# A change to a kernel

A Trainium2 kernel in raw Bass. Each change is traced through the code before it is run; then its result is given, and at the end why.

## The inputs

From the reference program:

~~~python
kernel_name = 'mk_macaron_d4_jaxref_r8_7e680e'
~~~

The reference program's inputs, by name, type and shape:

~~~text
L0_attn_x: float32 [4, 1024, 128]
L0_attn_Wq: float32 [128, 128]
L0_attn_Wk: float32 [128, 128]
L0_attn_Wv: float32 [128, 128]
L0_attn_Wfc: float32 [128, 128]
L0_ffn_router_w: float32 [8, 128]
L0_ffn_w1: float32 [8, 512, 128]
L0_ffn_b1: float32 [8, 512]
L0_ffn_w2: float32 [8, 128, 512]
L0_ffn_b2: float32 [8, 128]
L1_attn_w_qkv: float32 [128, 384]
L1_attn_w_out: float32 [128, 128]
L1_attn_b_out: float32 [128]
L1_ffn_w_gate: int32 [384, 128]
L1_ffn_w_up: int32 [384, 128]
L1_ffn_w_down: int32 [128, 384]
L2_attn_Wq: float32 [128, 128]
L2_attn_bq: float32 [128]
L2_attn_Wk: float32 [128, 128]
L2_attn_bk: float32 [128]
L2_attn_Wv: float32 [128, 128]
L2_attn_bv: float32 [128]
L2_attn_gamma: float32 []
L2_ffn_router_w: float32 [128, 8]
L2_ffn_router_b: float32 [8]
L2_ffn_w1: float32 [8, 128, 512]
L2_ffn_b1: float32 [8, 512]
L2_ffn_w2: float32 [8, 512, 128]
L2_ffn_b2: float32 [8, 128]
L3_attn_time_maa_x: float32 [128]
L3_attn_time_maa_w: float32 [128]
L3_attn_time_maa_k: float32 [128]
L3_attn_time_maa_v: float32 [128]
L3_attn_time_maa_r: float32 [128]
L3_attn_time_maa_g: float32 [128]
L3_attn_time_maa_w1: float32 [128, 160]
L3_attn_time_maa_w2: float32 [5, 32, 128]
L3_attn_time_decay: float32 [128]
L3_attn_time_decay_w1: float32 [128, 64]
L3_attn_time_decay_w2: float32 [64, 128]
L3_attn_time_faaaa: float32 [16, 8]
L3_attn_W_r: float32 [128, 128]
L3_attn_W_k: float32 [128, 128]
L3_attn_W_v: float32 [128, 128]
L3_attn_W_g: float32 [128, 128]
L3_attn_W_o: float32 [128, 128]
L3_attn_ln_gamma: float32 [128]
L3_attn_ln_beta: float32 [128]
L3_ffn_W_r: float32 [128, 128]
L3_ffn_W_k: float32 [128, 128]
L3_ffn_W_v: float32 [128, 128]
L3_ffn_mu_r: float32 [128]
L3_ffn_mu_k: float32 [128]
~~~

## The kernel

This version passes the check below. Parts that the changes do not touch are left out, as marked.

~~~python
from contextlib import ExitStack
import numpy as np
import concourse.bass as bass
import concourse.mybir as mybir
F32 = mybir.dt.float32
BF16 = mybir.dt.bfloat16
I32 = mybir.dt.int32
U32 = mybir.dt.uint32
ALU = mybir.AluOpType
ACT = mybir.ActivationFunctionType
AX = mybir.AxisListType
P = 128
B, S, D = 4, 1024, 128
T = B * S
CH = 512
# ... lines 16 to 32 left out
def need(eng, sem, count):
    if isinstance(count, int) and count <= 0:
        return
    eng.wait_ge(sem, count)
# ... lines 37 to 66 left out
def open_net(nc, st, ins):
    n = Net()
    n.ins = ins
    def sb(name, shape, dt=F32):
        return st.enter_context(nc.sbuf_tensor(name, shape, dt))
# ... lines 72 to 109 left out
class Norm:
    def __init__(self, nc, st, net, tag, dest, route, across=False, settled=False, joint=False, deep=False):
        self.across, self.settled, self.joint = across, settled, joint
        def sb(name, shape, dt=F32):
            return st.enter_context(nc.sbuf_tensor(f"{tag}_norm_{name}", shape, dt))
# ... lines 115 to 138 left out
        if route:
            self.own_route = sem("dve_route_step")
            self.lg, self.eq, self.one1, self.one2, self.lg2, self.mask, self.at = (
                sb(k, [P, TPC, E]) for k in ("logits", "equal", "one_hot1", "one_hot2", "logits2", "mask", "at"))
# ... lines 143 to 158 left out
    def view(self, t, c, width=D):
        if self.across:
            return t[:].rearrange("p (b n d) -> p b n d", b=B, d=width)[:, :, bass.ds(c, 1), :].rearrange(
# ... lines 162 to 167 left out
    def tile_at(self, c, i):
        return i * (NTT // B) + c if self.across else c * TPC + i
    def view3(self, t, c):
        if self.across:
            return t.rearrange("p (b n) r -> p b n r", b=B)[:, :, c, :]
# ... lines 173 to 220 left out
        ins = self.nc.scalar.activation(rows[:, i, :], x[:, i, :], ACT.Identity,
                                        bias=self.small(self.shifts, c)[:, i:i + 1],
                                        scale=self.rstd_at(c)[:, i:i + 1])
# ... lines 224 to 271 left out
    def place(self, dve, c):
# ... lines 273 to 279 left out
        own.then(nc.vector.tensor_tensor(self.at[:], self.rbank[:, P:P + TPC * E].rearrange("p (t e) -> p t e", e=E),
                                         region0, ALU.add))
        own.wait()
        own.then(nc.vector.tensor_tensor(self.rows2[:, :, 0, :], self.at[:], self.one1[:], ALU.mult))
        own.then(nc.vector.tensor_tensor(self.rows2[:, :, 1, :], self.at[:], self.one2[:], ALU.mult))
# ... lines 285 to 377 left out
    def turn(self, pe, c):
# ... lines 379 to 382 left out
        for i in range(TPC):
            s = slice(i * P, (i + 1) * P)
# ... lines 385 to 456 left out
def every_sequence(body):
    for b in range(B):
# ... lines 459 to 467 left out
    ins = net.ins
    return [(net.w1, ins[layer + "_w1"]), (net.bs, ins[layer + "_bs"]), (net.w2, ins[layer + "_w2"])]
def load_stage(nc, net, router):
    ins = net.ins
# ... lines 472 to 580 left out
def moe_stage(nc, net, tag, layer, func, dest):
    with Scope(nc) as st:
# ... lines 583 to 688 left out
        def _(dve):
            def bias(i, at):
                need(dve, hs_ready, i - 1)
                dve.wait_ge(hid_ready, i + 1)
                b1 = bcast(biases[:, bass.ds(at, FC)].rearrange("p (f a) -> p f a", a=1), [P, FC, P])
# ... lines 694 to 698 left out
            def prepare_y(i, at):
# ... lines 700 to 704 left out
                nc.vector.tensor_scalar(gb[:, i % 2, :], biases[:, bass.ds(at + FC, D)], gate_of(i), None,
# ... lines 706 to 718 left out
            at = {}
            for s in range(SLOTS + 2):
                if s < SLOTS:
                    if s % GROUP == 0:
                        at[s // GROUP] = slot_values(dve, net.slot_b, s, (E - 1) * BCOLS)
                    bias(s, at[s // GROUP][s % GROUP])
                if 1 <= s <= SLOTS:
                    prepare_y(s - 1, at[(s - 1) // GROUP][(s - 1) % GROUP])
# ... lines 727 to 746 left out
H = 16
HD = D // H
class Part:
    def __init__(self, nc, st, tag):
        self.nc, self.st, self.tag = nc, st, tag
    def sb(self, name, shape, dt=F32):
        return self.st.enter_context(self.nc.sbuf_tensor(f"{self.tag}_{name}", shape, dt))
# ... lines 754 to 783 left out
def head_mix_stage(nc, net, tag, src, dest, router):
    with Scope(nc) as st:
# ... lines 786 to 801 left out
        def coming(n, step):
            c, i = divmod(n, TPC)
# ... lines 804 to 817 left out
        def _(pe):
# ... lines 819 to 840 left out
            def turn_mixed(c):
# ... lines 842 to 844 left out
                for i in range(TPC):
                    s = slice(i * P, (i + 1) * P)
                    ins = nc.tensor.transpose(y_bank[:, s], mixed_tiles[:, c % 2, s], net.ident[:])
                ins.then_inc(mix_turned, 1)
            def project(c):
                pe.wait_ge(mixT_kept, c + 1)
                for i in range(TPC):
                    s = slice(i * P, (i + 1) * P)
# ... lines 853 to 856 left out
            for n in range(-3, NTT):
                c, i = divmod(n, TPC)
# ... lines 859 to 887 left out
        def _(act):
            def keep(n):
                at = D if is_summed(n) else 2 * D
                act.wait_ge(qkv_ready, n + 1)
                need(act, mixed, n - KV + 1)
                nc.scalar.activation(kv[:, n % KV, :], qkv_bank[n % 2][:, at:at + 2 * D], ACT.Copy).then_inc(kv_kept, 1)
# ... lines 894 to 908 left out
            for n in range(-3, NTT):
                c, i = divmod(n, TPC)
# ... lines 911 to 972 left out
        def _(dve):
            STEPS = 3
            chain = Chain(dve, own, 0)
            def times_keys(n):
                dve.wait_ge(kv_kept, n + 1)
                need(dve, s_ready, n - QK + 1)
                at = D if is_summed(n) else 0
                shape = [P, HD, H, H]
                q, k = grid(qkv_bank[n % 2][:, 0:D], H), grid(kv[:, n % KV, at:at + D], H)
# ... lines 982 to 998 left out
            def scale(n):
                c, i = divmod(n, TPC)
# ... lines 1001 to 1025 left out
            for n in range(-3, NTT):
                c, i = divmod(n, TPC)
# ... lines 1028 to 1244 left out
HPB = S // CH
TPB = S // P
# ... lines 1247 to 1251 left out
GROUP_ROWS = P // 2
QRING = 4
HRING = 2 * QRING
LEAD = 2
MROWS = 3
VCOL = 32
HEADS_SUMMED = 3
SUM_COLS = HEADS_SUMMED * (HD + 1)
def slot(t, h, start, rows):
    at = (h // 2 % 2) * GROUP_ROWS + start
    return t[at:at + rows, (h // 4 * 2 + h % 2) % QRING, :]
NLOADS = len(Q_RUNS) + len(K_RUNS)
def load_head(net, sp, q_parts, k_parts, b, h):
    for parts, t, runs in ((q_parts, net.Q, Q_RUNS), (k_parts, net.K, K_RUNS)):
        for at, count, p, step in runs:
            rows = parts[p:p + (count if step else 1), h * HD:(h + 1) * HD, b * S:(b + 1) * S]
            sp.dma_start(slot(t, h, at * HD, count * HD),
                         rows if step else rows.broadcast_to([count, HD, S])).then_inc(net.heads_loaded[h % HRING], 16)
def rope_stage(nc, net, tag, src, q_parts, k_parts):
    with Scope(nc) as st:
# ... lines 1272 to 1277 left out
        set_up, heads_clear, qk_ready, v_ready, turned = (
            part.sem(k) for k in ("set_up", "heads_clear", "qk_ready", "v_ready", "turned"))
# ... lines 1280 to 1282 left out
        stored = [part.sem(f"parts_stored{hf}") for hf in range(HPB)]
        block = st.block()
        def batches(eng, body):
            for c in range(NCH):
                body(c, c // HPB, c % HPB)
        @block.sync
        def _(sp):
            def body(c, b, hf):
# ... lines 1291 to 1293 left out
                        sp.dma_start(dst[p, :, c * CH:(c + 1) * CH], split[w][:, hf, p, :]).then_inc(stored[hf], 16)
                if c == HPB - 1:
                    for n in range(HPB):
                        sp.wait_ge(stored[n], 16 * 2 * NPART)
                    sp.wait_ge(heads_clear, 1)
                if c >= HPB - 1 and c - HPB + 1 < HRING - 1:
                    load_head(net, sp, q_parts, k_parts, 0, c - HPB + 1)
            batches(sp, body)
            for hf in range(HPB):
                sp.wait_ge(stored[hf], 16 * 2 * NPART * B)
        @block.tensor
        def _(pe):
            def body(c, b, hf):
                xc = src[:, c * CH:(c + 1) * CH]
                for n in range(4):
                    need(pe, turned, 2 * (c - 1) + n // 2 + 1)
                    nc.tensor.matmul(net.bank[n][:], net.L1_wqk[:, n, :], xc, start=True, stop=True).then_inc(qk_ready, 1)
                need(pe, v_kept, c)
                for i in range(TPC):
                    t = slice(i * P, (i + 1) * P)
                    ins = nc.tensor.matmul(net.bank[4][:, t], xc[:, t], net.L1_wv[:], start=True, stop=True)
                ins.then_inc(v_ready, 1)
            batches(pe, body)
        @block.scalar
        def _(act):
            def body(c, b, hf):
                need(act, stored[hf], 16 * 2 * NPART * b)
                for p in range(NPART):
                    for w in "qk":
                        act.wait_ge(part_in[w], c * NPART + p + 1)
                        nc.scalar.activation(split[w][:, hf, p, :], full[w][:, p, :], ACT.Copy).then_inc(part_out[w], 1)
                    if p == 0:
                        if c == 0:
                            act.wait_ge(set_up, 1)
                        act.wait_ge(v_ready, c + 1)
                        v = net.v1[:].rearrange("p t (h e) -> p t h e", e=HD + 1)[:, c * TPC:(c + 1) * TPC, :, 0:HD]
                        nc.scalar.activation(v, net.bank[4][:].rearrange("p (t h d) -> p t h d", h=H, d=HD),
                                             ACT.Copy).then_inc(v_kept, 1)
            batches(act, body)
        def rest(eng, c, w, p, hf):
            eng.wait_ge(part_in[w], c * NPART + p)
            eng.wait_ge(part_out[w], c * NPART + p)
        @block.gpsimd
        def _(pool):
            nc.gpsimd.memset(net.v1[:], 1.0).then_inc(set_up, 1)
            nc.gpsimd.memset(net.K[:], 1.0)
            nc.gpsimd.memset(net.Q[:], 0.0).then_inc(heads_clear, 1)
            def body(c, b, hf):
                for p in range(1, NPART):
                    rest(pool, c, "k", p, hf)
                    nc.gpsimd.tensor_tensor(full["k"][:, p, :], full["k"][:, p - 1, :], split["k"][:, hf, p - 1, :],
                                            ALU.subtract).then_inc(part_in["k"], 1)
            batches(pool, body)
        @block.vector
        def _(dve):
            def body(c, b, hf):
                pos = slice(hf * CH, (hf + 1) * CH)
                for n, w in enumerate("qk"):
                    dve.wait_ge(qk_ready, 4 * c + 2 * n + 2)
                    nc.vector.tensor_tensor(rot[w][:], net.bank[2 * n][:], cos[:, pos], ALU.mult)
                    nc.vector.tensor_tensor(rot2[w][:], net.bank[2 * n + 1][:], sin[:, pos], ALU.mult).then_inc(turned, 1)
                    need(dve, part_out[w], NPART * c)
                    dve.wait_ge(turned, 2 * c + n + 1)
                    nc.vector.tensor_tensor(full[w][:, 0, :], rot[w][:], rot2[w][:], ALU.add).then_inc(part_in[w], 1)
                for p in range(1, NPART):
                    rest(dve, c, "q", p, hf)
                    nc.vector.tensor_tensor(full["q"][:, p, :], full["q"][:, p - 1, :], split["q"][:, hf, p - 1, :],
                                            ALU.subtract).then_inc(part_in["q"], 1)
            batches(dve, body)
def attention_stage(nc, net, tag, dest, q_parts, k_parts, router):
    with Scope(nc) as st:
        assert router is None
        norm = Norm(nc, st, net, tag, dest, False)
        part = Part(nc, st, tag)
        RING = 5
        PAIRS = TPB // 2
        AHEAD = H - 2
        NMRING = 3
        SPANS = (3, 3, 3, 3, 2, 2)
        V1 = HD + 1
# ... lines 1374 to 1379 stand in the diff
        mcols = part.sb("m_cols", [P, NMRING, MROWS, TPB], BF16)
        ident16 = part.sb("ident16", [P, P], BF16)
        mparts = part.sb("m_parts", [MCOLS, 2, P], BF16)
        rd = part.sb("rden", [P, 2, TPB, HEADS_SUMMED])
        vb = part.sb("vb", [P, H, TPB, VCOL])
        sums = part.sb("sums", [P, CH])
        pv_sel = part.sb("pv_sel", [P, HPB * SUM_COLS])
        o = part.sb("o", [P, 2, TPB, D])
        oT = part.sb("oT", [P, S])
        loaded = net.heads_loaded
        m_rows = [part.sem(f"m_rows{n}") for n in range(2)]
        experts = part.sem("experts_loaded")
        (sel_loaded, v_clear, v_ready, a_ready, a_used, nm_split, split_step, s_ready, s_used, pv_step, sums_kept,
         over_step, y_added) = (part.sem(k) for k in (
             "sel_loaded", "v_clear", "v_ready", "a_ready", "a_used", "nm_split", "split_step", "s_ready", "s_used",
             "pv_step", "sums_kept", "over_step", "y_added"))
        pv_bank = net.bank[6]
        block = st.block()
        first_of = [sum(SPANS[:g]) for g in range(len(SPANS))]
        def a_bank(n):
            return net.banks[:, 2 * (n % 2):2 * (n % 2) + 2, :]
        def s_bank(n):
            return net.bank[(4, 5, 7)[n % 3]]
        def span(h):
            g = max(g for g in range(len(SPANS)) if first_of[g] <= h)
            return g, h - first_of[g], SPANS[g]
        def opens(h):
            return span(h)[1] == 0
        def closes(h):
            g, at, size = span(h)
            return at == size - 1
        def closed(u):
            if u < 0:
                return 0
            b, h = divmod(u, H)
            return b * len(SPANS) + span(h)[0] + (1 if closes(h) else 0)
        def ahead(b, h):
            if h < H:
                return b, h
            return None if is_last(b, B) else (b + 1, h - H)
        def before(b, h):
            if h > 0:
                return b, h - 1
            return None if is_first(b) else (b - 1, H - 1)
        def chunk(b, hf):
            return b * HPB + hf
        def p_at(b, h, kt):
            return ((b * H + h) * TPB + kt) % RING
        a_place, s_place = {}, {("max", 0, 0): 0}
        for v in range(LEAD):
            for qt in range(TPB):
                a_place["row", *divmod(v, H), qt] = len(a_place)
        for u in range(UNITS):
            b, h = divmod(u, H)
            for kt in range(TPB):
                if u + LEAD < UNITS:
                    a_place["row", *divmod(u + LEAD, H), kt] = len(a_place)
                for hf in range(HPB):
                    s_place["score", b, h, kt, hf] = len(s_place)
                if kt == TURN_AT and u + 1 < UNITS:
                    s_place["max", *divmod(u + 1, H)] = len(s_place)
                if kt == GATHER_AT and u > 0 and closes((u - 1) % H):
                    a_place["sums", *divmod(u - 1, H)] = len(a_place)
                if kt == END_AT and b > 0:
                    if h in (0, 1):
                        s_place["o", b - 1, h] = len(s_place)
                    if h in (2, 3):
                        a_place["y", b - 1, h - 2] = len(a_place)
                    if h in (5, 7):
                        s_place["xn", b - 1, h // 7] = len(s_place)
        a_place["sums", B - 1, H - 1] = len(a_place)
        for hf in range(HPB):
            s_place["o", B - 1, hf] = len(s_place)
        for hf in range(HPB):
            a_place["y", B - 1, hf] = len(a_place)
        for hf in range(HPB):
            s_place["xn", B - 1, hf] = len(s_place)
        @block.sync
        def _(sp):
            def rows(b, h):
                sp.wait_ge(s_used, s_place["max", b, h] + 1)
                for n in range(MROWS):
                    dst = slot(net.Q, h, KROWS + n, 1).rearrange("r (a t) -> r a t", t=P)
                    sp.dma_start(dst, mparts[n * TPB:(n + 1) * TPB, h % 2, :]).then_inc(m_rows[h % 2], 16)
            def body(b):
                for h in range(H):
                    rows(b, h)
                    fetched = ahead(b, h + HRING - 1)
                    if fetched:
                        last = before(b, h)
                        if last:
                            sp.wait_ge(s_ready, s_place["score", *last, TPB - 1, HPB - 1] + 1)
                        load_head(net, sp, q_parts, k_parts, *fetched)
            sp.dma_start(pv_sel[:], net.ins["pv_sel"]).then_inc(sel_loaded, 16)
            weights = expert_weights(net, "L2")
            for dst, w in weights:
                sp.dma_start(dst[:], w).then_inc(experts, 16)
            every_sequence(body)
            sp.wait_ge(experts, 16 * len(weights))
            for n in range(HRING):
                sp.wait_ge(loaded[n], 16 * NLOADS * B * H // HRING)
            for n in range(2):
                sp.wait_ge(m_rows[n], 16 * MROWS * B * H // 2)
        @block.tensor
        def _(pe):
            def take_a(n):
                need(pe, a_used, n - 1)
                return a_bank(n)
            def take_s(n):
                need(pe, s_used, n - 2)
                return s_bank(n)
            def big(b, h, qt, hf):
                if qt == 0 and hf == 0:
                    pe.wait_ge(loaded[h % HRING], (b * (H // HRING) + h // HRING + 1) * 16 * NLOADS)
                n = a_place["row", b, h, qt]
                out = take_a(n) if hf == 0 else a_bank(n)
                ins = nc.tensor.matmul(out[:, hf, :], slot(net.Q, h, 0, KROWS)[:, qt * P:(qt + 1) * P],
                                       slot(net.K, h, 0, KROWS)[:, hf * CH:(hf + 1) * CH], start=True, stop=True)
                if hf == HPB - 1:
                    ins.then_inc(a_ready, 1)
            def turn(b, h):
                v = b * H + h
                out = take_s(s_place["max", b, h])
                pe.wait_ge(nm_split, v + 1)
                nc.tensor.matmul(out[0:MCOLS, 0:P], mcols[:, v % NMRING].rearrange("p n q -> p (n q)"), ident16[:],
                                 start=True, stop=True).then_inc(s_ready, 1)
            def small(b, h, kt, hf):
                if kt == 0 and hf == 0:
                    pe.wait_ge(m_rows[h % 2], (b * (H // 2) + h // 2 + 1) * 16 * MROWS)
                out = take_s(s_place["score", b, h, kt, hf])
# ... lines 1510 to 1529 stand in the diff
                    pe.wait_ge(sel_loaded, 16)
                pe.wait_ge(sums_kept, done)
                out = take_a(a_place["sums", b, h])
                W = HPB * SUM_COLS
                for i in range(TPC):
                    ins = nc.tensor.matmul(out[:, 0, i * W:(i + 1) * W], sums[:, i * P:(i + 1) * P],
                                           pv_sel[:], start=True, stop=True)
                ins.then_inc(a_ready, 1)
            def turn_o(b, hf):
                out = take_s(s_place["o", b, hf])
                pe.wait_ge(a_used, a_place["sums", b, H - 1] + 1)
                for i in range(TPC):
                    ins = nc.tensor.transpose(out[:, i * P:(i + 1) * P], o[:, b % 2, i * HPB + hf, :], net.ident[:])
                ins.then_inc(s_ready, 1)
            def project(b, hf):
                out = take_a(a_place["y", b, hf])
                pe.wait_ge(s_used, s_place["o", b, hf] + 1)
                for i in range(TPC):
                    t = slice(hf * CH + i * P, hf * CH + (i + 1) * P)
                    ins = nc.tensor.matmul(out[:, 0, i * P:(i + 1) * P], oT[:, t], net.L1_wout[:], start=True, stop=True)
                ins.then_inc(a_ready, 1)
            def turn_norm(b, hf):
                out = take_s(s_place["xn", b, hf])
                pe.wait_ge(norm.xn_ready, chunk(b, hf) + 1)
                rows = norm.turned_rows(chunk(b, hf))
                for i in range(TPC):
                    ins = nc.tensor.transpose(out[:, i * P:(i + 1) * P], rows[:, i, :], net.ident[:])
                ins.then_inc(s_ready, 1)
            def end_of_sequence(b, h):
                if h in (0, 1):
                    turn_o(b, h)
                if h in (2, 3):
                    project(b, h - 2)
                if h in (5, 7):
                    turn_norm(b, h // 7)
            def body(b):
                if is_first(b):
                    for h in range(LEAD):
                        for qt in range(TPB):
                            for hf in range(HPB):
                                big(b, h, qt, hf)
                            if h == 1 and qt == 3:
                                turn(b, 0)
                for h in range(H):
                    fetched, last, turned = ahead(b, h + LEAD), before(b, h), ahead(b, h + 1)
                    for kt in range(TPB):
                        for hf in range(HPB):
# ... lines 1577 to 1594 stand in the diff
        @block.scalar
        def _(act):
            def exp(b, h, kt):
                need(act, pv_step, ((b * H + h) * TPB + kt - RING) // 2 + 1)
                for hf in range(HPB):
                    n = s_place["score", b, h, kt, hf]
                    act.wait_ge(s_ready, n + 1)
                    nc.scalar.activation(pT[:, p_at(b, h, kt), hf * CH:(hf + 1) * CH], s_bank(n), ACT.Exp,
                                         scale=HD ** -0.5).then_inc(s_used, 1)
            def keep_max(b, h):
                n = s_place["max", b, h]
                need(act, m_rows[h % 2], (b * (H // 2) + h // 2) * 16 * MROWS)
                act.wait_ge(s_ready, n + 1)
                nc.scalar.activation(mparts[:, h % 2, :], s_bank(n)[0:MCOLS, 0:P], ACT.Copy).then_inc(s_used, 1)
            def evacuate(b, h):
                done = closed(b * H + h)
                act.wait_ge(pv_step, (b * H + h + 1) * PAIRS)
                if done > 1:
                    u = b * H + h - span(h)[2]
                    act.wait_ge(a_ready, a_place["sums", *divmod(u, H)] + 1)
                nc.scalar.activation(sums[:], pv_bank[:], ACT.Copy).then_inc(sums_kept, 1)
            def keep_o(b, hf):
                n = s_place["o", b, hf]
                if b > 0:
                    act.wait_ge(a_ready, a_place["y", b - 1, hf] + 1)
                act.wait_ge(s_ready, n + 1)
                nc.scalar.activation(oT[:, hf * CH:(hf + 1) * CH], s_bank(n), ACT.Copy).then_inc(s_used, 1)
            def keep_norm(b, hf):
                n = s_place["xn", b, hf]
                act.wait_ge(s_ready, n + 1)
                nc.scalar.activation(norm.view(dest, chunk(b, hf)), s_bank(n).rearrange("p (t d) -> p t d", d=D),
                                     ACT.Copy).then_inc(s_used, 1)
            def spread(b, hf, i):
                c = chunk(b, hf)
                if i == 0:
                    act.wait_ge(norm.shift_ready, c + 1)
                    if c > 0:
                        act.wait_ge(s_ready, s_place["xn", *divmod(c - 1, HPB)] + 1)
                rows, x = norm.turned_rows(c), norm.view(net.x, c)
                ins = nc.scalar.activation(rows[:, i, :], x[:, i, :], ACT.Identity, bias=norm.small(norm.shifts, c)[:, i:i + 1],
                                           scale=norm.rstd_at(c)[:, i:i + 1])
                if i == TPC - 1:
                    ins.then_inc(norm.xn_ready, 1)
            def end_of_sequence(b, h, kt):
                if kt == END_AT and h in (0, 1):
                    keep_o(b, h)
                if kt >= 4 and h in (4, 6):
                    spread(b, h // 6, kt - 4)
                if kt == END_AT and h in (5, 7):
                    keep_norm(b, h // 7)
            def body(b):
                if is_first(b):
                    keep_max(b, 0)
                for h in range(H):
                    last, turned = before(b, h), ahead(b, h + 1)
                    for kt in range(TPB):
# ... lines 1651 to 1657 stand in the diff
            every_sequence(body)
            evacuate(B - 1, H - 1)
            for h in range(H):
                for kt in range(TPB):
                    end_of_sequence(B - 1, h, kt)
        @block.gpsimd
        def _(pool):
            def split_max(b, h):
                v = b * H + h
                steps = Chain(pool, split_step, 4 * v)
                parts, left = mcols[:, v % NMRING], nm[:, v % NMRING, :]
                if v >= NMRING:
                    pool.wait_ge(s_ready, s_place["max", *divmod(v - NMRING, H)] + 1)
                pool.wait_ge(a_used, a_place["row", b, h, TPB - 1] + 1)
                for n in range(MROWS - 1):
                    steps.then(nc.gpsimd.tensor_copy(parts[:, n, :], left))
                    steps.wait()
                    steps.then(nc.gpsimd.tensor_tensor(rem[:, n, :], left, parts[:, n, :], ALU.subtract))
                    steps.wait()
                    left = rem[:, n, :]
                nc.gpsimd.tensor_copy(parts[:, MROWS - 1, :], left).then_inc(nm_split, 1)
            def copy_v(b, h):
                need(pool, pv_step, ((b - 1) * H + h + 1) * PAIRS)
                nc.gpsimd.tensor_copy(vb[:, h, :, span(h)[1] * V1:(span(h)[1] + 1) * V1],
                                      net.v1[:, bass.ds(b * TPB, TPB), h * (HD + 1):(h + 1) * (HD + 1)]).then_inc(v_ready, 1)
            def end_of_sequence(b, h):
                if h in (2, 3):
                    add_bias(b, h - 2)
                if h in (3, 5):
                    norm.rstd_pow(pool, chunk(b, h // 5))
            def add_bias(b, hf):
                c = chunk(b, hf)
                x3 = net.x[:, bass.ds(c * CH, CH)].rearrange("p (t d) -> p t d", d=D)
                b_out = bcast(net.L1_bout[:].rearrange("p (a d) -> p a d", a=1), [P, TPC, D])
                pool.wait_ge(a_used, a_place["y", b, hf] + 1)
                nc.gpsimd.tensor_tensor(x3, x3, b_out, ALU.add).then_inc(norm.x_whole, 1)
            def body(b):
                if is_first(b):
                    nc.gpsimd.tensor_copy(ident16[:], net.ident[:])
                    nc.gpsimd.memset(vb[:], 0.0).then_inc(v_clear, 1)
                    pool.wait_ge(v_clear, 1)
                    for h in range(LEAD):
                        copy_v(b, h)
                    split_max(b, 0)
                    for h in range(LEAD, AHEAD):
                        copy_v(b, h)
                    for h in range(1, LEAD - 1):
                        split_max(b, h)
                for h in range(H):
                    done, copied = ahead(b, h + LEAD - 1), ahead(b, h + AHEAD)
                    if done:
                        split_max(*done)
                    if not is_first(b):
                        end_of_sequence(b - 1, h)
                    if copied:
                        copy_v(*copied)
            every_sequence(body)
            for h in range(H):
                end_of_sequence(B - 1, h)
        @block.vector
        def _(dve):
            def largest(b, h, qt):
                v, n = b * H + h, a_place["row", b, h, qt]
                if qt == 0:
                    need(dve, nm_split, v - NMRING + 1)
                dve.wait_ge(a_ready, n + 1)
                nc.vector.tensor_reduce(nm[:, v % NMRING, qt:qt + 1], a_bank(n).rearrange("p a t -> p (a t)"), AX.X, ALU.max,
                                        negate=True).then_inc(a_used, 1)
            def over(b, h):
                g, at, size = span(h)
                n = a_place["sums", b, h]
                chain = Chain(dve, over_step, closed(b * H + h) - 1)
                dve.wait_ge(a_ready, n + 1)
                if g == 0 and b > 1:
                    dve.wait_ge(s_ready, s_place["o", b - 2, HPB - 1] + 1)
                pv = a_bank(n)[:, 0, 0:TPC * HPB * SUM_COLS].rearrange(
                    "p (t s e) -> p t s e", s=HEADS_SUMMED, e=V1)[:, :, 0:size]
                rden = rd[:, g % 2, :, 0:size]
                chain.then(nc.vector.reciprocal(rden, pv[:, :, :, HD]))
                chain.wait()
                first = first_of[g] * HD
                nc.vector.tensor_tensor(o[:, b % 2, :, first:first + size * HD].rearrange("p t (s d) -> p t s d", d=HD),
                                        pv[:, :, :, 0:HD],
                                        bcast(rden.rearrange("p t (s a) -> p t s a", a=1), [P, TPB, size, HD]),
# ... lines 1742 to 1754 left out
            def body(b):
                if is_first(b):
                    for h in range(LEAD):
                        for qt in range(TPB):
                            largest(b, h, qt)
                for h in range(H):
                    fetched, last = ahead(b, h + LEAD), before(b, h)
                    for qt in range(TPB):
                        if fetched:
                            largest(*fetched, qt)
                        if qt == GATHER_AT and last and closes(last[1]):
                            over(*last)
# ... lines 1767 to 1769 left out
            over(B - 1, H - 1)
            for h in range(H):
                for qt in range(TPB):
                    end_of_sequence(B - 1, h, qt)
# ... lines 1774 to 1784 left out
        ins = self.net.ins
# ... lines 1786 to 1810 left out
def decay_stage(nc, net, tag, src, dest, router):
    with Scope(nc) as st:
# ... lines 1813 to 1816 left out
        qT, kT, qd, kd = (part.sb(k, [P, 2, B, P]) for k in ("qT", "kT", "qd", "kd"))
        kb, aT = part.sb("kb", [P, B, D]), part.sb("aT", [P, B, P])
        v1, state = part.sb("v1", [P, 2, B, W1]), part.sb("state", [P, 2, B, W1])
        den, rden, y = part.sb("den", [P, B]), part.sb("rden", [P, B]), part.sb("y", [P, B, D])
# ... lines 1821 to 1828 left out
        def pair(t, m):
# ... lines 1830 to 1835 left out
        def _(pe):
# ... lines 1837 to 1841 left out
            def rows(n):
                need(pe, kv_biased, n)
                need(pe, carried, 2 * n)
                for b in range(B):
# ... lines 1846 to 1848 left out
            def scores(n):
                pe.wait_ge(qk_kept, 2 * (n + 1))
                need(pe, divided, 2 * n)
                for b in range(B):
# ... lines 1853 to 1855 left out
            def update(n):
                pe.wait_ge(weighted, n + 1)
                for b in range(B):
# ... lines 1859 to 1861 left out
            def sums(n):
# ... lines 1863 to 1865 left out
                for b in range(B):
# ... lines 1867 to 1927 left out
        def _(dve):
            def weight(n):
# ... lines 1930 to 1933 left out
                for m in range(2):
                    kv = kv_bank[m][:].rearrange("p (b e) -> p b e", b=2)
                    nc.vector.tensor_tensor(pair(kb, m), kv[:, :, 0:D],
                                            bcast(net.L2_bk_row[:].rearrange("p (a d) -> p a d", a=1), [P, 2, D]), ALU.add)
                    ins = nc.vector.tensor_tensor(pair(v1[:, n % 2], m)[:, :, 0:D], kv[:, :, D:2 * D],
# ... lines 1939 to 1941 left out
                nc.vector.tensor_tensor(qd[:, n % 2], qT[:, n % 2], bcast(q_power.rearrange("p (a t) -> p a t", a=1), [P, B, P]),
# ... lines 1943 to 1945 left out
            def decay(n):
                dve.wait_ge(a_ready, n + 1)
                nc.vector.tensor_tensor(aT[:], num_bank[0][:].rearrange("p (b t) -> p b t", b=B),
                                        bcast(w_decay.rearrange("p (a t) -> p a t", a=1), [P, B, P]),
                                        ALU.mult).then_inc(at_ready, 1)
            def carry(n):
                dve.wait_ge(state_ready, n + 1)
                need(dve, carried, 2 * n)
                for m in range(2):
                    nc.vector.scalar_tensor_tensor(pair(state[:, (n + 1) % 2], m), pair(state[:, n % 2], m), s_power,
                                                   kv_bank[m][:, 0:2 * W1].rearrange("p (b e) -> p b e", b=2),
                                                   ALU.mult, ALU.add).then_inc(carried, 1)
            def divide(n):
# ... lines 1959 to 1968 left out
                for m in range(2):
                    sums = num_bank[m][:, 0:2 * W1].rearrange("p (b e) -> p b e", b=2)
                    steps.then(nc.vector.tensor_tensor(
                        pair(y, m), sums[:, :, 0:D],
                        bcast(rden[:, 2 * m:2 * m + 2].rearrange("p (b a) -> p b a", a=1), [P, 2, D]), ALU.mult))
                for m in range(2):
                    dve.wait_ge(own, n * 4 + 3 + m)
                    nc.vector.tensor_tensor(x[:, 2 * m:2 * m + 2], x[:, 2 * m:2 * m + 2], pair(y, m),
# ... lines 1977 to 2003 left out
def rwkv_ffn_stage(nc, net, tag, src, dest, weights, out=None):
    with Scope(nc) as st:
# ... lines 2006 to 2030 left out
        def _(pe):
            def keys(c):
                begins = c % HPB == 0
# ... lines 2034 to 2041 left out
                pe.wait_ge(late_kept, c // HPB + 1)
                for i in range(TPC):
                    at = c * CH + i * P
                    before = late[:, c // HPB % 2, :] if begins and i == 0 else src[:, at - 1:at + P - 1]
                    r_out = r_bank[c % 2][:, i * P:(i + 1) * P]
                    nc.tensor.matmul(r_out, src[:, at:at + P], r_now[:], start=True, stop=False)
                    ins = nc.tensor.matmul(r_out, before, r_old[:], start=False, stop=True)
                ins.then_inc(r_ready, 1)
            def values(c):
                pe.wait_ge(squared, c + 1)
                need(pe, y_added, c - 1)
                for i in range(TPC):
                    t = slice(i * P, (i + 1) * P)
# ... lines 2055 to 2067 left out
        def _(act):
            def first_tile_late(c):
# ... lines 2070 to 2073 left out
                nc.scalar.activation(late[:, c // HPB % 2, 1:P], src[:, c * CH:c * CH + P - 1], ACT.Copy).then_inc(late_kept, 1)
# ... lines 2075 to 2082 left out
            for c in range(-2, NCH + 2):
# ... lines 2084 to 2089 left out
                if 0 <= c < NCH:
# ... lines 2091 to 2094 left out
                    if c + 1 < NCH and (c + 1) % HPB == 0:
# ... lines 2096 to 2174 left out
def time_mix_stage(nc, net, tag, src, dest, weights):
    with Scope(nc) as st:
# ... lines 2177 to 2197 left out
        k_ready, r_ready, v_ready, g_ready = (part.sem(f"{k}_ready") for k in "krvg")
# ... lines 2199 to 2214 left out
        def _(pe):
# ... lines 2216 to 2269 left out
            def project(c):
                pe.wait_ge(yg_ready, c + 1)
                for i in range(TPC):
                    t = slice(i * P, (i + 1) * P)
# ... lines 2274 to 2278 left out
            for c in range(NCH):
                last = c - 1
# ... lines 2281 to 2286 left out
                if c > 0:
                    center(last)
                linear(c, "r", R, r_bank, r_ready)
                repeat(c, 1)
                linear(c, "v", V, v_bank, v_ready)
                if c > 0:
                    variance(last)
                linear(c, "g", G, g_bank, g_ready)
                for j in range(HD):
                    if j + 2 < HD:
                        repeat(c, j + 2)
                    if j == HD - 1 and c > 0:
                        norm.turn(pe, last)
# ... lines 2300 to 2304 left out
                    if j == 3 and c > 0:
                        project(last)
# ... lines 2307 to 2317 left out
        def _(act):
# ... lines 2319 to 2358 left out
            for c in range(NCH):
                last = c - 1
# ... lines 2361 to 2365 left out
                if c > 0:
                    squares(last)
# ... lines 2368 to 2370 left out
                keep(c, vT, v_bank, v_ready, v_kept)
                if c > 0:
                    deviation(last)
                nc.scalar.preload_act_table_set("silu_and_others")
                gate(c)
                if c > 0:
                    scale(last)
                if c + 1 < NCH:
                    squash(c + 1)
                if c > 0:
                    norm.keep(act, last)
# ... lines 2382 to 2400 left out
        def _(dve):
# ... lines 2402 to 2405 left out
            def first_mix(c):
                begins = c % HPB == 0
# ... lines 2408 to 2429 left out
            def begin_state(c):
                need(dve, rs_ready, scans(c, 0))
                if c % HPB == 0:
# ... lines 2433 to 2468 left out
            for c in range(NCH):
                last = c - 1
                mix(c, W)
                if c > 0:
                    add_bonus(last)
# ... lines 2474 to 2478 left out
                for j in range(HD):
# ... lines 2480 to 2484 left out
                    if j == 2 and c > 0:
                        normalize(last)
                    if j == 3 and c > 0:
                        gated(last)
                    if j == 4 and c > 0:
                        add(last)
                        stats(last)
                    if j == 6 and c > 0:
                        norm.apply(dve, last)
# ... lines 2494 to 2512 left out
def build(nc, ins, out):
    with Scope(nc) as st:
# ... lines 2515 to 2523 left out
        stages = [lambda s, d: moe_stage(nc, net, "ffn0a", "L0", ACT.Gelu, None),
# ... lines 2525 to 2532 left out
                  lambda s, d: rwkv_ffn_stage(nc, net, "ffn3a", s, d, last),
                  lambda s, d: time_mix_stage(nc, net, "mix3", s, d, last),
                  lambda s, d: rwkv_ffn_stage(nc, net, "ffn3b", s, None, last, out),
                  ]
        for n, stage in enumerate(stages[:STAGES]):
            if n == 5:
                tables.close()
            if n == 9:
                experts.close()
                last = TimeMixWeights(nc, net, Part(nc, st.enter_context(Scope(nc)), "mix3"))
# ... lines 2543 to 2547 left out
def lay_out(inputs):
# ... lines 2549 to 2569 left out
    half = np.concatenate([np.arange(1, HD, 2), np.arange(0, HD, 2)])
    turned = (np.arange(H)[:, None] * HD + half[None, :]).reshape(-1)
# ... lines 2572 to 2609 left out
    f, e = np.divmod(np.arange(HPB * SUM_COLS), SUM_COLS)
    a["pv_sel"] = (np.arange(P)[:, None] % (HPB * VCOL) == (f * VCOL + e)[None, :]).astype(np.float32)
# ... lines 2612 to 2621 left out
def kernel(**inputs):
# ... lines 2623 to 2625 left out
    arrays, ins = {}, {}
    for name, a in lay_out(inputs).items():
        arrays[f"in_{name}"] = np.ascontiguousarray(a)
        ins[name] = nc.dram_tensor(f"in_{name}", list(a.shape), mybir.dt.from_np(a.dtype), kind="ExternalInput").ap()
# ... lines 2630 to 2632 left out
    return r.results[0]["out_x"].reshape(B, S, D)
~~~

## The check

Each version is built for the chip and then run in the instruction-level simulator with its race detector on. The run must end, and the outputs must be finite and agree with the reference within bounds. A version can fail by a data race, a semaphore race, a deadlock, NaN or inf, wrong values, a read of memory that it has not written, or a refusal by the build. The simulator fills memory that was never written with NaN and refuses most reads of bytes that still belong to an earlier tile.

## Change 1, to the kernel above

~~~diff
--- before.py
+++ after.py
@@ -1374,6 +1374,7 @@
         UNITS = B * H
         MCOLS = MROWS * TPB
         TURN_AT, GATHER_AT, END_AT = 4, 4, 6
+        PV_LAG = 3
         pT = part.sb("pT", [P, RING, S])
         nm = part.sb("nm", [P, NMRING, TPB])
         rem = part.sb("m_rem", [P, 2, TPB])
@@ -1510,20 +1511,26 @@
                 nc.tensor.matmul(out[:], slot(net.K, h, 0, KROWS + MROWS)[:, kt * P:(kt + 1) * P],
                                  slot(net.Q, h, 0, KROWS + MROWS)[:, hf * CH:(hf + 1) * CH],
                                  start=True, stop=True).then_inc(s_ready, 1)
-            def pv(b, h, pair):
-                if pair == 0:
-                    pe.wait_ge(v_ready, b * H + h + 1)
-                    need(pe, sums_kept, closed(b * H + h - 1))
-                pe.wait_ge(s_used, s_place["score", b, h, 2 * pair + 1, HPB - 1] + 1)
+            def pv(row):
+                unit, half = divmod(row, TPB)
+                pair, half = divmod(half, 2)
+                b, h = divmod(unit, H)
+                if pair == 0 and half == 0:
+                    pe.wait_ge(v_ready, unit + 1)
+                    need(pe, sums_kept, closed(unit - 1))
+                if half == 0:
+                    pe.wait_ge(s_used, s_place["score", b, h, 2 * pair + 1, HPB - 1] + 1)
+                cols = slice(half * CH // 2, (half + 1) * CH // 2)
                 for odd in range(2):
                     kt = 2 * pair + odd
                     for hf in range(HPB):
                         at = (odd * HPB + hf) * VCOL
-                        ins = nc.tensor.matmul(pv_bank[at:at + VCOL, :], vb[:, h, kt, :],
-                                               pT[:, p_at(b, h, kt), hf * CH:(hf + 1) * CH],
+                        q = pT[:, p_at(b, h, kt), hf * CH:(hf + 1) * CH]
+                        ins = nc.tensor.matmul(pv_bank[at:at + VCOL, cols], vb[:, h, kt, :], q[:, cols],
                                                start=(opens(h) and pair == 0), stop=(closes(h) and pair == PAIRS - 1),
                                                skip_group_check=True)
-                ins.then_inc(pv_step, 1)
+                if half == 1:
+                    ins.then_inc(pv_step, 1)
             def gather(b, h):
                 done = closed(b * H + h)
                 if done == 1:
@@ -1577,18 +1584,17 @@
                             if fetched:
                                 big(*fetched, kt, hf)
                             small(b, h, kt, hf)
-                        if kt == 1 and last:
-                            pv(*last, PAIRS - 1)
                         if kt == TURN_AT and turned:
                             turn(*turned)
-                        if kt >= 3 and kt % 2 == 1:
-                            pv(b, h, (kt - 3) // 2)
+                        if (b * H + h) * TPB + kt >= PV_LAG:
+                            pv((b * H + h) * TPB + kt - PV_LAG)
                         if kt == GATHER_AT and last and closes(last[1]):
                             gather(*last)
                         if kt == END_AT and not is_first(b):
                             end_of_sequence(b - 1, h)
             every_sequence(body)
-            pv(B - 1, H - 1, PAIRS - 1)
+            for row in range(UNITS * TPB - PV_LAG, UNITS * TPB):
+                pv(row)
             gather(B - 1, H - 1)
             for h in range(H):
                 end_of_sequence(B - 1, h)
@@ -1651,7 +1657,7 @@
                         exp(b, h, kt)
                         if kt == TURN_AT and turned:
                             keep_max(*turned)
-                        if kt == 1 and last and closes(last[1]):
+                        if kt == PV_LAG - 1 and last and closes(last[1]):
                             evacuate(*last)
                         if not is_first(b):
                             end_of_sequence(b - 1, h, kt)
~~~

### Trace

1. The diff, hunk by hunk.
 - Hunk 1 adds the constant `PV_LAG = 3`.
 - Hunk 2 makes `pv` take a flat row. A pair's four matmuls, 512 columns wide, become two calls of four matmuls, 256 columns wide, on `pv_bank` (`net.bank[6]`). It touches `v_ready`, `sums_kept`, `s_used`, `pv_step` and `pT`.
 - Hunk 3 calls `pv` on each tile row, three rows late, and drains the last three rows at the end.
 - Hunk 4 moves ACT's `evacuate` from `kt == 1` to `kt == 2`; it touches `pv_bank` and `sums`.

2. Row numbering. At unit u and tile kt, R = 8u + kt. R = 3 gives row 0: unit 0, pair 0, half 0. R = 4 gives row 1: pair 0, half 1. A middle trip, R = 8, gives row 5: unit 0, pair 2, half 1. UNITS is 64, so the last R of the loop is 511, giving row 508. The tail `range(509, 512)` supplies rows 509, 510 and 511. Every row is issued once and in order.

3. Does `pv` read `pT` before ACT has written it? Half 0 of pair p runs at R = 2p + 3 within the flat count and waits for `s_used` at `s_place["score", b, h, 2 * pair + 1, HPB - 1] + 1`. That score, row 2p + 1, was issued two rows earlier. ACT raises `s_used` in queue order, so tile 2p is covered too. Half 1 follows on the same PE queue, behind that wait. Nothing is open here.

4. Can ACT overwrite a `pT` slot still to be read by half 1? `exp` of flat row r waits for `pv_step` at (r - 5) // 2 + 1. Rows r = 5 and r = 6 wait for 1, which is pair 0 complete. The increment sits on the last matmul of half 1. The Trainium skill (TensorE page) states that matmuls start and end in program order, so half 0 and all earlier quadrants have finished. The slots are safe.

5. Does the later increment make a cycle? Pair p now ends at R = 2p + 4, after `small` of that row. `exp` rows 2p + 5 and 2p + 6 need it. For `small` of row R, `take_s` needs `s_used` of place n - 2, meaning the score three places earlier, in about row R - 2. To reach R = 2p + 4 the PE therefore needs `exp` row 2p + 2, which needs pair p - 2, finished at R = 2p. With p = 3: R = 10 needs `exp` row 8, which needs pair 1, done at R = 6. There is slack and no cycle.

6. The evacuation at a span's end. The last pair of unit u - 1 has rows 6 and 7, issued at kt = 1 and kt = 2 of unit u. ACT evacuates after `exp` of kt = 2. That `exp` (relative row 10) needs pair 2 of the earlier unit, issued at kt = 0. `evacuate` waits for `pv_step` at 4u in total, reached at kt = 2. At kt = 3 the PE issues row 0 of unit u behind `need(pe, sums_kept, closed(unit - 1))`. `small` at kt = 3 is already queued and depends on older exps only. `gather` at kt = 4 waits for the same `sums_kept`. ACT's read of bank 6 thus lies between the last write of the old span and the first of the new one, with no same-bank conflict and no deadlock.

7. Other users of the counts. `copy_v` waits for `pv_step` at whole units times PAIRS, four per unit as before, since only half 1 increments. The first touch of `vb` waits for `v_ready` at `pair == 0 and half == 0`. The tail `evacuate(B - 1, H - 1)` waits for 64 * 4 = 256, reached by row 511.

8. Operand legality. Output is `pv_bank[at:at + 32, cols]` with at = 0, 32, 64, 96, and cols 0:256 or 256:512. Moving operand is 128 by 256. One fp32 bank holds 512 columns, so both halves fit bank 6. No buffer grows.

9. The accumulate flag. The line is `start=(opens(h) and pair == 0)`, with no term in `half`. Does one start per quadrant still hold? For h = 0, pair 0, quadrant 0 (odd 0, hf 0):
 - Row 0, half 0, start: the bits of bank 6 × quadrant 0 are cleared; cols 0:256 get tile 0's product and their bits are set.
 - Row 1, half 1, start again: the Trainium skill (PSUM page) says a `first_mm` matmul clears bits over the whole 2 KiB bank in the quadrants written, whichever bytes it writes. The bits of cols 0:256 are cleared, the data stays; cols 256:512 are written and set.
 - Row 2 (pair 1, half 0), no start: cols 0:256 have clear bits, so tile 2's product overwrites tile 0's partial sum.
 - Row 3 (pair 1, half 1): cols 256:512 have set bits and add correctly.
 
 The same happens in the other three quadrants, with tile 1 lost in the odd ones. In the old code each quadrant had one start over all 512 columns, so nothing was cleared after being written.

10. Does anything mask it? `skip_group_check=True` removes the group check on these matmuls. Later heads of the span only accumulate, and their `vb` columns for head 0 are zero, so they cannot restore the loss. `gather` sums the odd and even quadrants through `pv_sel`, so both losses reach `over`. The denominator column loses the same terms, so the reciprocal stays finite: the softmax is renormalised over 768 of 1024 keys.

11. Extent. `opens(h)` holds for six heads per sequence (0, 3, 6, 9, 12, 14). For each, queries in the first 256 columns of each 512-column half are affected, half of all queries. Key tiles 0 and 1, a quarter of the keys, are dropped. No memory is unwritten and no NaN is produced.

12. Weighing. Waits, rings and evacuation order close in steps 3 to 7. The second start of step 9 acts on every schedule and raises no error. The forecast is finite but wrong attention outputs; the remaining doubt is whether the bounds are loose enough to hide them.

Verdict before the run: it gives wrong values (chance of passing: 6 in 100).

### Result

The version produced NaN or inf.

~~~text
NonfiniteError: attn1_rden has 16 nonfinite elements, 0.06510416666666666%
~~~

## Trying a fix

Step 9 found the fault. `attn1_rden` holds reciprocals of the denominators that lost tiles 0 and 1; a query whose remaining exponentials all underflow likely gives 1/0, so step 10's finiteness fails. The 16 is 0.0651 % of 24576, which is the number of elements in `over`'s broadcast read of `rden`, 128 by 8 by 3 by 8. `start` needs `half == 0`.

~~~diff
--- before.py
+++ after.py
@@ -1528,5 +1528,5 @@
                         q = pT[:, p_at(b, h, kt), hf * CH:(hf + 1) * CH]
                         ins = nc.tensor.matmul(pv_bank[at:at + VCOL, cols], vb[:, h, kt, :], q[:, cols],
-                                               start=(opens(h) and pair == 0), stop=(closes(h) and pair == PAIRS - 1),
+                                               start=(opens(h) and pair == 0 and half == 0), stop=(closes(h) and pair == PAIRS - 1),
                                                skip_group_check=True)
                 if half == 1:
~~~

Half 0 of pair 0 now clears each quadrant of bank 6 once. Half 1 finds columns 256:512 with clear bits and overwrites the old span there; every later row adds. `stop` stays on both halves of the last pair, where it does nothing to the bits. No wait, count or buffer changes, and the exp, evacuation and `copy_v` orders recounted without a cycle. A race that the nonfinite values hid is the remaining risk. Chance of passing: 93 in 100.

The patched version passed the check.

The run confirms that `half == 0` in the start clears the fault under the simulator; the patched version was not run on a chip. The patch cures: one start per quadrant opens each span, and the sums are whole. It gives up no overlap and no part of the change. `stop` needs no such term, since it changes no written bits. No run tested the moved `evacuate` alone.

## Why change 1 failed

The rule that decides the case is on the Trainium skill's PSUM page: a `first_mm` matmul clears the written bits, not the data, of the whole bank in each quadrant it writes. Before the change, each quadrant's one start matmul covered all 512 columns, so no later start of the same span could clear bits just set.

That underflow made the reciprocal nonfinite stays likely, since no input to it is printed. A chip would be harmed too: the page measured such a second start losing partial sums without an error (this kernel not run).

The trace in hindsight. Step 9 found the real cause; step 10 went wrong. It said the denominator "loses the same terms, so the reciprocal stays finite". That assumed the 768 remaining keys always leave a denominator whose reciprocal is finite, and this went unchecked.

Two printed places tell against it. `largest` reduces with `ALU.max, negate=True` over both halves of the row, so the one term certain to be near 1 is at the row's maximum key. `over` takes a plain reciprocal of column `HD`, with no floor. If the maximum is in tile 0 or 1, nothing in the code bounds the rest away from zero. That should have made NaN or inf a live outcome.

Step 11's "no NaN is produced" closed nonfinite values on the same assumption, and step 12 carried it into its forecast of finite but wrong outputs. How often underflow happens depends on the inputs, so the number of nonfinite values could not be derived from the code.

One count in step 5 is loose. Where no `max`, `o` or `xn` place comes between, its "about row R - 2" fits only the first half of `small`: for `hf == 1`, `need(pe, s_used, n - 2)` reaches the first half of row R - 1. So R = 10 needs part of `exp` row 9, which needs pair 2, done at R = 8. There is less slack than stated, but still no cycle, and the patched version ran to its end.

To carry over. When a PSUM accumulation is split by columns within one bank and quadrant, check that no start is issued there while another column group has begun and still has terms to add; where the groups interleave, only the first matmul of the accumulation may carry start. A start that comes after the earlier columns' sums are complete clears their bits but not their data, and does no harm to them. If lost terms feed a softmax denominator, ask whether the term at the maximum can be lost before calling its reciprocal finite.
